# A change to a kernel

A Trainium2 kernel in raw Bass. Each change is traced through the code before it is run; then its result is given, and at the end why.

## The inputs

From the reference program:

~~~python
kernel_name = 'mk_gnn_resnorm_d1_gnn_r8_119b18'
_drawn_inputs = setup_inputs
def setup_inputs(seed: int=0):
    np.random.seed(seed)
    _w = jnp.asarray
    def _rec_inputs():
        import jax
        import jax.numpy as jnp
        _gk = jax.random.key(seed)
        x = -0.0003713 + 1 * jax.random.normal(jax.random.fold_in(_gk, 1), (12500, 128), jnp.float32)
        _s = jax.random.randint(jax.random.fold_in(_gk, 2), (100000,), 0, 12500, jnp.int32)
        _d = jax.random.randint(jax.random.fold_in(_gk, 3), (100000,), 0, 12500, jnp.int32)
        _loop = jnp.arange(12500, dtype=jnp.int32)
        src = jnp.concatenate([_s, _d, _loop])
        dst = jnp.concatenate([_d, _s, _loop])
        _o = jnp.argsort(dst, stable=True)
        src = src[_o]
        dst = dst[_o]
        edge_type_8 = jax.random.randint(jax.random.fold_in(_gk, 12), (212500,), 0, 8, jnp.int32)
        return (x, src, dst, edge_type_8)
    x, src, dst, edge_type_8 = _rec_inputs()
    def _L0_gnn_setup():
        import jax, jax.numpy as jnp
        import numpy as np
        N_NODES = 12500
        N_EDGES = 75000
        HID = 128
        N_ETYPES = 8
        key = jax.random.key(seed)
        ks = jax.random.split(key, 10)
        s = 1.0 / np.sqrt(HID)
        return {'h': jax.random.normal(ks[0], (N_NODES, HID), dtype=jnp.float32), 'edge_index': jax.random.randint(ks[1], (2, N_EDGES), 0, N_NODES, dtype=jnp.int64), 'edge_type': jax.random.randint(ks[2], (N_EDGES,), 0, N_ETYPES, dtype=jnp.int64), 'message_W': jax.random.uniform(ks[3], (N_ETYPES, HID, HID), jnp.float32, -s, s), 'message_b': jax.random.uniform(ks[4], (N_ETYPES, HID), jnp.float32, -s, s), 'gru_w_ih': jax.random.uniform(ks[5], (3 * HID, HID), jnp.float32, -s, s), 'gru_w_hh': jax.random.uniform(ks[6], (3 * HID, HID), jnp.float32, -s, s), 'gru_b_ih': jax.random.uniform(ks[7], (3 * HID,), jnp.float32, -s, s), 'gru_b_hh': jax.random.uniform(ks[8], (3 * HID,), jnp.float32, -s, s)}
    _L0_gnn_all = _L0_gnn_setup()
    _L0_gnn_in = {k: v for k, v in _L0_gnn_all.items() if k in ('message_W', 'message_b', 'gru_w_ih', 'gru_w_hh', 'gru_b_ih', 'gru_b_hh')}
    del _L0_gnn_all
    return {'x': x, 'src': src, 'dst': dst, 'edge_type_8': edge_type_8, 'L0_gnn_message_W': _L0_gnn_in['message_W'], 'L0_gnn_message_b': _L0_gnn_in['message_b'], 'L0_gnn_gru_w_ih': _L0_gnn_in['gru_w_ih'], 'L0_gnn_gru_w_hh': _L0_gnn_in['gru_w_hh'], 'L0_gnn_gru_b_ih': _L0_gnn_in['gru_b_ih'], 'L0_gnn_gru_b_hh': _L0_gnn_in['gru_b_hh']}
def setup_inputs(seed=0):
    import zlib
    import numpy as np
    out = dict(_drawn_inputs(seed))
    spreads = {}
    factors = {'L0_gnn_gru_b_ih': 4.308, 'L0_gnn_gru_b_hh': 5.666}
    for name, (base, spread) in spreads.items():
        noise = np.random.default_rng([zlib.crc32(name.encode()), seed]).standard_normal(out[name].shape)
        drawn = base * np.exp(spread * noise) if base else spread * noise
        out[name] = jnp.asarray(drawn.astype(out[name].dtype))
    for name, factor in factors.items():
        out[name] = (out[name] * factor).astype(out[name].dtype)
    return out
~~~

## The kernel

This version passes the check below. Parts that the changes do not touch are left out, as marked.

~~~python
from contextlib import ExitStack
import concourse.bass as bass
from concourse import mybir
P = 128
F32 = mybir.dt.float32
BF16 = mybir.dt.bfloat16
I32 = mybir.dt.int32
ALU = mybir.AluOpType
ACT = mybir.ActivationFunctionType
AX = mybir.AxisListType.X
EPS = 1e-5
NEWTON = 3
def gnn_kernel(nc, x, src, dst, etype, w_msg, b_msg, w_ih, w_hh, b_ih, b_hh, out):
    ds = bass.ds
    NODES, HID = x.shape
    EDGES = src.shape[0]
    TYPES = w_msg.shape[0]
    NODE_TILES = -(-NODES // P)
    NODE_LAST = NODES - (NODE_TILES - 1) * P
    GATE = 3 * HID
    SPAN = 16
    CODES = SPAN * TYPES
    WINDOW = 64
    LAG = 2
    EARLY = 11
    EARLY_GROUPS = (6, 6, 5)
    EARLY_START = (0, 6, 12)
    EARLY_ROUND = 17
    EARLY_TILES = EARLY * EARLY_ROUND
    EARLY_EDGES = EARLY_TILES * P
    ROW_TILES = 12
    ROW_EDGES = 1625
    ROW_SLOTS = ROW_TILES * P
    ROWS = -(-(EDGES - EARLY_EDGES) // ROW_EDGES)
    ROW_REST = EDGES - EARLY_EDGES - (ROWS - 1) * ROW_EDGES
    PACKED_TILES = ROWS * ROW_TILES
    GROUPS = (6, 5, 5)
    START = (0, 6, 11)
    ROUND = 16
    LAST_TILES = -(-ROW_REST // P)
    USED_TILES = (ROWS - 1) * ROW_TILES + LAST_TILES
    ROUNDS = EARLY + USED_TILES // ROUND
    PACKED_COLS = (ROUNDS - EARLY + 1) * ROUND
# ... lines 44 to 50 stand in the diff
    LAST_WINDOW_TILE = SPARE_TILE - GROUPS[2]
    LAST_ROW, LAST_ROW_SLOT = divmod(LAST_WINDOW_TILE, ROW_TILES)
    assert PACKED_TILES <= PACKED_COLS and SPARE_TILE == (ROUNDS - EARLY) * ROUND and LAST == NODE_TILES - 1 and HID == P
    assert GROUPS[1] < EARLY_GROUPS[1] and SPARE_SLOT < EARLY_ROUND and ROWS == LAST_ROW + 2 and LAST_ROW_SLOT * P >= 512
    LAST_BOUND = -1000.0 * (NODES + LAST_ROW) + LAST * P
    SAMPLE = 16
    FETCH_EVERY = 6
    FETCH_AHEAD, FETCH_BEHIND = 16, 8
    FETCH_ROUNDS = tuple(range(EARLY + FETCH_EVERY, LAST, FETCH_EVERY))
    SYNC_ROUNDS = tuple(range(EARLY + FETCH_EVERY + FETCH_EVERY // 2, LAST, FETCH_EVERY))
    FETCH_SLOT = (ROUND - 1) % ROW_TILES
    FETCH_STEP = FETCH_EVERY * ROUND // ROW_TILES
    FETCH_TILE = GROUPS[2] - 1
    assert FETCH_EVERY * ROUND % ROW_TILES == 0 and (FETCH_EVERY - 1) * (FETCH_AHEAD + FETCH_BEHIND) + FETCH_BEHIND == P
    REACH = (P + SPAN + SAMPLE) // SAMPLE
    GROUP_REACH = ((EARLY_GROUPS[0] - 1) * P + WINDOW - SPAN + SAMPLE) // SAMPLE
    SAMPLES = ROW_EDGES // SAMPLE + 1
    PART = ROW_EDGES + 2
    WIDE = (SAMPLES - 1 + GROUP_REACH) * SAMPLE + 1
    OVER = WIDE - ROW_EDGES
    LOOPS_MAX = 127
    STAGES = 7
    SRC_BITS, TYPE_BITS, NEXT_BITS = 14, 3, 4
    SHIFT = SRC_BITS + TYPE_BITS + NEXT_BITS
    assert NODES <= 1 << SRC_BITS and LOOPS_MAX < 1 << STAGES and OVER <= ROW_EDGES
    PIECE = ROW_EDGES // 6
    LOOSE = 96
    BLOCKS = -(-EDGES // (P * P))
    EDGE_TILES = -(-EDGES // P)
    FULL = EDGES // P - (BLOCKS - 1) * P
    REST = EDGES % P
    PAD_ROW = NODES + P
    ACC_ROWS = (NODE_TILES + 1) * P
    assert PAD_ROW < ACC_ROWS and NODES + WINDOW <= ACC_ROWS
    LOTS = (0, 36 * P, 57 * P, 78 * P, ACC_ROWS)
    N_MESSAGES_ZERO = 4
    PARTS = 3
    APPLIED = 3 * WINDOW
    TURNED = APPLIED + HID
    TYPE_ROW = 2 * TYPES
    HALF = P // 2
    assert TYPE_ROW + 2 * TYPES <= HALF == WINDOW
    NO_LOOP = float(TYPES)
    acc = nc.dram_tensor("message_rows", (ACC_ROWS, HID), F32, kind="Internal").ap()
    ctx = ExitStack()
    with ctx:
        def sb(name, shape, dt=F32):
            return ctx.enter_context(nc.sbuf_tensor(name, shape, dt))
        def pb(name):
            return ctx.enter_context(nc.psum_tensor(name, [P, 512], F32))
        def sem(name):
            return ctx.enter_context(nc.semaphore(name))
        src_T = sb("src_T", [P, TILES], I32)
        rel_T = sb("rel_T", [P, TILES])
        code_T = sb("code_T", [P, TILES])
        kinds_T = sb("kinds_T", [P, TILES, 2])
        first_early = sb("first_early", [1, EARLY_TILES], I32)
        offset_early = sb("offset_early", [1, EARLY_TILES], I32)
# ... lines 109 to 113 left out
        src_e, dst_e, type_e = [early_rows(n).bitcast(I32).rearrange("p (b e) -> p b e", e=P) for n in range(3)]
        src_f, type_f, rel_f = [early_rows(n).rearrange("p (b e) -> p b e", e=P) for n in range(3, 6)]
        work = sb("work", [P, WIDE + 4 * PART], I32)
        def part(n):
            a = WIDE + (n - 1) * PART
            return work[0:ROWS, 0:WIDE] if n == 0 else work[0:ROWS, a:a + PART]
        dst_row, src_row, type_row, keep_row, moves_row = [part(n) for n in range(5)]
        word_row = src_row
        src_words, rel_words, type_words, next_words = [part(n).bitcast(F32) for n in range(4)]
        keep_f, moves_f = part(3).bitcast(F32), part(4).bitcast(F32)
        shift_words = moves_row
        loops_words = work[0:1, WIDE:WIDE + ACC_ROWS // 2].bitcast(F32)
        loops_T = work[0:1, WIDE:WIDE + ACC_ROWS // 2].bitcast(BF16)
        assert ACC_ROWS // 2 <= 4 * PART
        first_packed = work[0:1, 0:PACKED_COLS]
        dst_before = sb("dst_before", [P, 1], I32)
        row_first = sb("row_first", [P, 1])
        row_kept = sb("row_kept", [P, 1])
        row_over = sb("row_over", [P, 1])
        row_bound = sb("row_bound", [P, 3], I32)
        row_tiles_first = sb("row_tiles_first", [P, ROW_TILES], I32)
        row_void = sb("row_void", [P, P])
        row_reach = sb("row_reach", [P, SAMPLES])
        row_group_reach = sb("row_group_reach", [P, SAMPLES])
        row_ahead = sb("row_ahead", [P, 3])
        bound = sb("bound", [1, EARLY], I32)
        early_ahead = sb("early_ahead", [1, EARLY])
        early_rise = sb("early_rise", [1, EARLY_TILES])
        N_BAD = 20
        extremes = sb("extremes", [P, N_BAD])
        bad = sb("bad", [P, N_BAD])
        bad_sum = sb("bad_sum", [1, 1])
        fits = sb("fits", [1, 1], I32)
        ident = sb("ident", [P, P])
        ones = sb("ones", [P, P])
        row0 = sb("row0", [P, P])
        earlier = sb("earlier", [P, P])
        iota_i = sb("iota_i", [P, CODES], I32)
        iota_f = sb("iota_f", [P, CODES])
        spare_i = sb("spare_i", [P, 1], I32)
        first_index = sb("first_index", [P, 1], I32)
        spare_f = sb("spare_f", [P, 1])
        spread = sb("spread", [1, P], BF16)
        w_type = sb("w_type", [P, TYPES, HID])
        b_type = sb("b_type", [P, HID])
        w_ih_rows = sb("w_ih_rows", [P, 3, HID])
        w_hh_rows = sb("w_hh_rows", [P, 3, HID])
        w_ih_T = sb("w_ih_T", [P, GATE])
        w_hh_T = sb("w_hh_T", [P, GATE])
        bi_row = sb("bi_row", [1, GATE])
        bh_row = sb("bh_row", [1, GATE])
        gate_bias = sb("gate_bias", [1, 512])
        bias_rest = sb("bias_rest", [1, 512])
        bias_part = [sb(f"bias_part{n}", [1, 512], BF16) for n in range(PARTS)]
        bias_parts = sb("bias_parts", [P, 512], BF16)
        rows012 = sb("rows012", [P, P], BF16)
        zeros_f = sb("zeros_f", [P, 512])
        messages_T = sb("messages_T", [P, ACC_ROWS])
# ... lines 172 to 178 stand in the diff
        b_wide = rows_second[:, 0:TYPES, :].rearrange("p t d -> p (t d)")
        node_mask = [sb(f"node_mask{c}", [P, n, WINDOW], BF16) for c, n in enumerate(EARLY_GROUPS)]
        type_mask = [sb(f"type_mask{c}", [P, n, HALF], BF16) for c, n in enumerate(EARLY_GROUPS)]
        onehot = [sb(f"onehot{c}", [P, n, CODES]) for c, n in enumerate(EARLY_GROUPS)]
        counts = sb("counts", [P, 3, WINDOW])
        loops = sb("loops", [1, P], BF16)
        loop_row = sb("loop_row", [1, 3, WINDOW])
        loop_counts = sb("loop_counts", [1, 3, WINDOW])
        END_COLS = WINDOW + HID
        last_sums = messages_T[:, 0:TYPES * END_COLS].rearrange("p (t n) -> p t n", t=TYPES)
        last_x_turned = messages_T[:, TYPES * END_COLS:TYPES * END_COLS + P]
        last_x_tile = messages_T[:, TYPES * END_COLS + P:TYPES * END_COLS + P + HID]
        last_messages = messages_T[:, LAST * P:(LAST + 1) * P]
        assert TYPES * END_COLS + P + HID <= (EARLY + 4) * P
        fetch_src = w_ih_rows[:, 0, :].bitcast(I32)
        fetch_index = bias_part[0][0:1, :].bitcast(I32).rearrange("o (s e) -> o s e", e=P)
        sync_index = bias_part[1][0:1, :].bitcast(I32).rearrange("o (s e) -> o s e", e=P)
        sync_room = w_hh_rows[:, 0, :]
        def sets(name, cols, dt=F32):
            return [sb(f"{name}{s}", [P, cols], dt) for s in range(2)]
        x_next = sb("x_next", [P, HID])
        x_turned = sb("x_turned", [P, P])
        x_T = sb("x_T", [P, P])
        messages = sb("messages", [P, P])
        x_tile = sets("x_tile", HID)
        out_tile = sets("out_tile", HID)
        t_y = sets("t_y", HID)
        rz = sets("rz", 2 * HID)
        t_rh = sets("t_rh", HID)
        t_pre = sets("t_pre", HID)
        t_n = sets("t_n", HID)
        t_d = sets("t_d", HID)
        t_zd = sets("t_zd", HID)
        t_h = sets("t_h", HID)
        stats = sets("stats", nc.vector.BN_STATS_DIM)
        mean_var = sets("mean_var", nc.vector.BN_AGGR_DIM)
        var_half = sets("var_half", 1)
        half_bits = sets("half_bits", 1, I32)
        root_a = sets("root_a", 1)
        rstd = sets("rstd", 1)
        G_COLS = BLOCKS * P
        g_src_T, g_type_T, g_dst_T, g_raw_f = [work[:, n * G_COLS:(n + 1) * G_COLS].bitcast(F32) for n in range(4)]
        g_raw = work[:, 3 * G_COLS:4 * G_COLS].rearrange("p (b e) -> p b e", e=P)
        g_square = [onehot[0][:, k, :] for k in range(EARLY_GROUPS[0])]
        g_idx = sb("g_idx", [P, 1], I32)
        g_col = sb("g_col", [P, 1])
        g_wide = g_square[0]
        g_types = sb("g_types", [P, TYPES])
        g_rows = t_h[1]
        g_rows_T = g_square[1]
        g_same = g_square[2]
        g_before = g_square[3]
        g_n = sb("g_n", [P, 1])
        g_first = sb("g_first", [P, 1])
        g_rise = sb("g_rise", [P, 1])
        g_row = sb("g_row", [P, 1], I32)
        g_msg = g_square[4]
        g_sum = g_square[5]
# ... lines 237 to 295 left out
        gathered = [sem(f"gathered{c}") for c in range(3)]
        gathered_ahead = [sem(f"gathered_ahead{c}") for c in range(3)]
        gathered_other = [sem(f"gathered_other{c}") for c in range(3)]
        gathered_last = [sem(f"gathered_last{k}") for k in range(ROUND + 1)]
        masks_ready = [sem(f"masks_ready{c}") for c in range(3)]
        onehot_ready = [sem(f"onehot_ready{c}") for c in range(3)]
        tiles_done = [sem(f"tiles_done{c}") for c in range(3)]
# ... lines 303 to 323 left out
        x_T_ready = sem("x_T_ready")
        messages_ready = sem("messages_ready")
        gates_ready = sem("gates_ready")
        rz_ready = sem("rz_ready")
        rh_ready = sem("rh_ready")
        pre_ready = sem("pre_ready")
        n_ready = sem("n_ready")
        d_ready = sem("d_ready")
        zd_ready = sem("zd_ready")
        h_ready = sem("h_ready")
        y_ready = sem("y_ready")
        stats_ready = sem("stats_ready")
        mv_ready = sem("mv_ready")
        root_steps = sem("root_steps")
        out_ready = sem("out_ready")
        out_stored = sem("out_stored")
        g_pad = sem("g_pad")
        g_raw_in = sem("g_raw_in")
        g_raw_f_ready = sem("g_raw_f_ready")
        g_turned = sem("g_turned")
        g_turned_copied = sem("g_turned_copied")
        g_bias_zero = sem("g_bias_zero")
        g_bias_in = sem("g_bias_in")
        g_idx_ready = sem("g_idx_ready")
        g_wide_ready = sem("g_wide_ready")
        g_gathered = sem("g_gathered")
        g_xt_ready = sem("g_xt_ready")
        g_xt_copied = sem("g_xt_copied")
        g_prod_ready = sem("g_prod_ready")
        g_step = sem("g_step")
        g_msg_ready = sem("g_msg_ready")
        g_sum_ready = sem("g_sum_ready")
        g_sum_copied = sem("g_sum_copied")
        g_added = sem("g_added")
        g_acc_in = sem("g_acc_in")
        g_acc_turned = sem("g_acc_turned")
        g_acc_copied = sem("g_acc_copied")
        block = ctx.enter_context(nc.Block())
        N_FILLED = 3
        ROOT_STEPS = 3 + 2 * NEWTON
        PACK = ("rise", "differ", "first", "keep", "wrong", "worst", "shift", "next", "kinds", "low", "word",
                *(f"{name}{b}" for b in range(STAGES) for name in ("moves", "moved")),
                "src", "type", "next_kind", "shifts", "rel")
        AT = {name: 6 * (n + 1) for n, name in enumerate(PACK)}
        N_CONSTS = 7
        N_ZEROED = 9
        DST_DMAS, ROW_DMAS, N_WEIGHTS = 7, 4, 9
        N_TURNED = 4
        FIELDS = 4
        CHUNKS = ROW_TILES // 4
        FIELD_STEPS = {(EARLY - 3 + n // 6, n // 2 % 3): (n, n + 1) for n in range(0, 12, 2)}
        G_TURNS = [(a, b0, min(4, BLOCKS - b0)) for a in range(3) for b0 in range(0, BLOCKS, 4)]
        offset_lots = [(row, a, min(row.shape[1], SPARE_TILE + 1 - a))
                       for row, a in ((gate_bias, 0), (bias_rest, 512), (bi_row, 1024))]
        assert offset_lots[-1][1] + offset_lots[-1][2] == SPARE_TILE + 1
        def sync_fetches(r):
            return isinstance(r, int) and r in SYNC_ROUNDS
# ... lines 381 to 387 stand in the diff
                                  skip_runtime_bounds_check_because="it is a product of comparisons")
        def early(r):
            return isinstance(r, int) and r < EARLY
        def groups(r):
            if early(r):
                return tuple((c, EARLY_GROUPS[c], EARLY_START[c]) for c in range(3))
            return tuple((c, GROUPS[c], START[c]) for c in range(3))
        def column(r, start):
            return r * EARLY_ROUND + start if early(r) else r * ROUND + (COLUMN + start)
        def packed(r, start):
            return r * ROUND + (start - EARLY * ROUND)
        def since(r, first):
            return not isinstance(r, int) or r >= first
        def of(j):
            return int(isinstance(j, int) and j == NODE_TILES - 1)
        def each_round(engine, body, packed_body):
            for r in range(EARLY + 1):
                body(r)
            with engine.Fori(EARLY + 1, LAST) as r:
                packed_body(r)
        def each_node_tile(engine, body):
            body(0)
            with engine.Fori(1, NODE_TILES) as j:
                body(j)
        def update_room(j):
            s = of(j)
            if isinstance(j, int) and j >= NODE_TILES - 2:
                return rz[s][:, HID:2 * HID], t_n[s], t_h[s]
            return gates[:, 2 * HID:3 * HID], gates[:, HID:2 * HID], gates[:, 0:HID]
        def gates_of(j):
            return turn if isinstance(j, int) and j == LAST else gates
        def x_tile_of(j):
            return last_x_tile if isinstance(j, int) and j == LAST - 1 else x_tile[of(j)]
        def rz_done(j):
            alone = NODE_TILES - 2
            return j + 1 + alone if isinstance(j, int) and j >= alone else (j + 1) * 2
        def wait_used(engine, semaphore, count):
            if not (isinstance(count, int) and count == 0):
                engine.wait_ge(semaphore, count)
        @block.sync
        def _(sp):
            def rows_of(values, a, b):
                return values[EARLY_EDGES + a * ROW_EDGES:EARLY_EDGES + b * ROW_EDGES].rearrange("(r c) -> r c", c=ROW_EDGES)
            def line(values, a, b):
                return values[a:b].rearrange("(p c) -> p c", p=1)
            def load_early(tile, values, block, done):
                n = min(P, EARLY_TILES - block * P)
                sp.dma_start(tile[0:n, block, :],
                             values[block * P * P:(block * P + n) * P].rearrange("(p e) -> p e", e=P)).then_inc(done, 16)
            whole, rest = ROWS - 1, EDGES - ROW_REST
            def load_rows(tile, values, done):
                sp.dma_start(tile[LOOSE:whole, 0:ROW_EDGES], rows_of(values, LOOSE, whole)).then_inc(done, 16)
                with nc.allow_non_contiguous_dma(reason="the edge that follows each row, once"):
                    sp.dma_start(tile[0:whole, ROW_EDGES:ROW_EDGES + 1],
                                 values[EARLY_EDGES + ROW_EDGES:EDGES:ROW_EDGES].rearrange("(r c) -> r c", c=1)).then_inc(done, 16)
                sp.dma_start(tile[whole:ROWS, 0:ROW_REST], line(values, rest, EDGES)).then_inc(done, 16)
            with nc.allow_non_contiguous_dma(reason="the indices of the first gather, once"):
                sp.dma_start(first_index[:, :], src[0:P].rearrange("(p c) -> p c", c=1)).then_inc(first_index_in, 16)
# ... lines 446 to 490 left out
            def sync_rows(r, behind):
                m, step = divmod(r - EARLY - FETCH_EVERY // 2 - 1, FETCH_EVERY)
                if m < 0 or m >= len(SYNC_ROUNDS) or behind and sync_fetches(r):
# ... lines 494 to 496 left out
                if step == 0 and not behind:
                    sp.wait_ge(sync_index_in[m % 2], (m // 2 + 1) * 16)
                    if m > 0:
                        sp.wait_ge(tiles_done[2], r)
# ... lines 501 to 515 left out
            with sp.If(flag):
# ... lines 517 to 542 left out
                for r in range(EARLY + 1, LAST):
# ... lines 544 to 549 left out
                    if fetches(r - 1) and m < len(FETCH_ROUNDS):
                        sp.wait_ge(tiles_done[2], r)
                        load_fetch_index(m)
                load_x(last, NODE_LAST)
                store_out(last - LAG - 1)
                load_x_tile(last - LAG)
                sp.dma_start(last_x_tile, x[(last - 1) * P:last * P, :]).then_inc(last_x_tile_in, 16)
                store_out(last - LAG)
                store_out(last - 1)
                store_out(last, NODE_LAST, 1)
                sp.wait_ge(out_stored, 16 * NODE_TILES)
            with sp.Else():
                def load_blocks(a, values):
                    sp.wait_ge(g_pad, a + 1)
                    whole = (BLOCKS - 1) * P * P
                    sp.dma_start(g_raw[:, 0:BLOCKS - 1, :],
                                 values[0:whole].rearrange("(b p e) -> p b e", p=P, e=P)).then_inc(g_raw_in, 16)
                    sp.dma_start(g_raw[0:FULL, BLOCKS - 1, :],
                                 values[whole:whole + FULL * P].rearrange("(p e) -> p e", e=P)).then_inc(g_raw_in, 16)
                    sp.dma_start(g_raw[FULL:FULL + 1, BLOCKS - 1, 0:REST],
                                 values[EDGES - REST:EDGES].rearrange("(p e) -> p e", p=1)).then_inc(g_raw_in, 16)
                for a, values in enumerate((src, etype, dst)):
                    load_blocks(a, values)
                sp.wait_ge(g_bias_zero, 1)
                sp.dma_start(b_wide[0:1, :], b_msg.rearrange("(o t) d -> o (t d)", o=1)).then_inc(g_bias_in, 16)
                sp.wait_ge(g_added, 16 * (EDGE_TILES + 1))
                def load_acc(j):
                    wait_used(sp, g_acc_copied, j)
                    sp.dma_start(g_acc[:, :], acc[ds(j * P, P), :]).then_inc(g_acc_in, 16)
                def finish(j, n=P):
                    load_x(j, n)
                    load_x_tile(j, n)
                    store_out(j, n)
                each_node_tile(sp, load_acc)
                load_bias()
                finish(0)
                with sp.Fori(1, NODE_TILES - 1) as j:
                    finish(j)
                finish(NODE_TILES - 1, NODE_LAST)
                sp.wait_ge(out_stored, 16 * NODE_TILES)
        @block.gpsimd
        def _(pool):
            nc.gpsimd.memset(ident[:], 0.0).then_inc(consts, 1)
            nc.gpsimd.memset(ones[:], 1.0).then_inc(consts, 1)
            nc.gpsimd.iota(iota_i[:], pattern=[[1, CODES]], base=0, channel_multiplier=0).then_inc(consts, 1)
            nc.gpsimd.iota(bound[:], pattern=[[P, EARLY]], base=-P * (LAG - 1), channel_multiplier=0).then_inc(consts, 1)
            nc.gpsimd.iota(row_bound[:], pattern=[[4 * P // ROUND, 3]], base=P * (EARLY - LAG + 1),
                           channel_multiplier=ROW_TILES * P // ROUND).then_inc(consts, 1)
            nc.gpsimd.iota(spare_i[:], pattern=[[0, 1]], base=NODES, channel_multiplier=1).then_inc(consts, 1)
            pool.wait_ge(consts, 6)
            nc.gpsimd.affine_select(out=ident[:], in_=ident[:], compare_op=ALU.not_equal, fill=1.0, base=0,
                                    pattern=[[-1, P]], channel_multiplier=1)
            nc.gpsimd.affine_select(out=earlier[:], in_=ones[:], compare_op=ALU.is_gt, fill=0.0, base=0,
                                    pattern=[[-1, P]], channel_multiplier=1).then_inc(consts, 1)
            def gather(to, index, done):
                nc.gpsimd.indirect_dma_start(
                    out=to, out_offset=None, in_=x[:, :],
# ... lines 607 to 623 stand in the diff
                               gathered_last[k] if r == LAST else (gathered_other if other(r) else gathered)[c])
            pool.wait_ge(first_index_in, 16)
            gather(rows[:, 0, :], first_index[:, 0:1], gathered[0])
            pool.wait_ge(src_ready, 1)
            for c, n, start in groups(0):
                gather_early(0, c, n - (c == 0), start + (c == 0))
            pool.wait_ge(src_ready, 2)
            for c, n, start in groups(1):
                gather_early(1, c, n, start)
            flag = load_flag(pool)
            with pool.If(flag):
                pool.wait_ge(src_ready, 3)
                for r in range(2, EARLY):
                    for c, n, start in groups(r):
                        gather_early(r, c, n, start)
                pool.wait_ge(fields_copied, CHUNKS)
                for r in range(EARLY, ROUNDS):
                    gather_packed(r)
                pool.wait_ge(tiles_done[2], FETCH_ROUNDS[-1] + 1)
                gather(rows[:, SPARE_SLOT, :], src_T[:, SPARE_COL:SPARE_COL + 1], gathered_last[SPARE_SLOT])
            with pool.Else():
                pool.wait_ge(messages_zero, N_MESSAGES_ZERO)
                nc.gpsimd.dma_start(acc.rearrange("(p r) d -> p (r d)", p=P), messages_T[:, :]).then_inc(g_added, 16)
                pool.wait_ge(g_added, 16)
                with pool.Fori(1, EDGE_TILES + 1) as due:
                    pool.wait_ge(fits_ready, 1)
                    pool.wait_ge(g_idx_ready, due)
                    nc.gpsimd.indirect_dma_start(
                        out=g_rows[:, :], out_offset=None, in_=x[:, :],
                        in_offset=bass.IndirectOffsetOnAxis(ap=g_idx[:, 0:1], axis=0),
                    ).then_inc(g_gathered, 16)
                    pool.wait_ge(fits_ready, 1)
                    pool.wait_ge(g_sum_copied, due)
                    nc.gpsimd.indirect_dma_start(
                        out=acc[:, :], out_offset=bass.IndirectOffsetOnAxis(ap=g_row[:, 0:1], axis=0),
                        in_=g_sum[:, :], in_offset=None, compute_op=ALU.add,
                    ).then_inc(g_added, 16)
                    pool.wait_ge(g_added, (due + 1) * 16)
        @block.scalar
        def _(act):
            def copy(to, value):
                return nc.scalar.activation(to, value, ACT.Copy)
            act.wait_ge(src0_in, 16)
            copy(src_f[:, 0, :], src_e[:, 0, :]).then_inc(src_f_ready, 1)
            act.wait_ge(src_turned, 1)
            copy(src_T[:, 0:EARLY_ROUND], turn[:, 0:EARLY_ROUND]).then_inc(src_ready, 1)
            copy(src_T[:, EARLY_ROUND:P], turn[:, EARLY_ROUND:P]).then_inc(src_ready, 1)
            with nc.allow_non_contiguous_dma(reason="the first dst of every early edge tile, once"):
                act.dma_start(first_early[0:1, :],
                              dst[0:EARLY_EDGES:P].rearrange("(p e) -> p e", p=1)).then_inc(first_in, 16)
            extra = EARLY_TILES - P
            act.wait_ge(early_src_in, 16)
            copy(src_f[0:extra, 1, :], src_e[0:extra, 1, :]).then_inc(src_f_ready, 1)
            act.wait_ge(src_turned, 2)
            copy(src_T[:, P:EARLY_TILES], agg[0][:, 0:extra]).then_inc(src_ready, 1)
            act.wait_ge(early_type_in, 32)
            copy(type_f[:, 0, :], type_e[:, 0, :])
# ... lines 681 to 704 left out
            def copy_sums(r, c):
                act.wait_ge(tiles_done[c], r + 1)
                wait_used(act, applied, r)
                last_window = isinstance(r, int) and r == LAST and c == 2
                to = last_sums[:, :, 0:WINDOW] if last_window else sums[:, :, c * WINDOW:(c + 1) * WINDOW]
                read = copy(to, agg[c][:, :].rearrange("p (n t) -> p t n", t=TYPES))
                if isinstance(r, int) and r == LAST:
# ... lines 712 to 775 left out
            def copy_field(n):
# ... lines 777 to 779 left out
                to = (src_T[:, EARLY_TILES:END], rel_T[:, EARLY_TILES:END],
# ... lines 781 to 803 left out
            def fetch_rows(r, behind):
                m, step = divmod(r - EARLY - 1, FETCH_EVERY)
                if m >= len(FETCH_ROUNDS) or behind and fetches(r):
# ... lines 807 to 814 left out
                for p, number in enumerate(numbers, a):
                    act.dma_start(rows[p:p + 1, SPARE_SLOT, :], x[ds(number, 1), :]).then_inc(fetched[m % 2], 16)
            def packed_round(r):
# ... lines 818 to 821 left out
                for c in range(3):
                    act.wait_ge(tiles_done[c], r + 1)
# ... lines 824 to 829 left out
            def last_round():
                r = LAST
# ... lines 832 to 851 left out
            with act.If(flag):
# ... lines 853 to 856 left out
                for r in range(EARLY + 1, LAST):
# ... lines 858 to 885 left out
        def _(dve):
# ... lines 887 to 910 left out
            nc.vector.memset(src_T[:, EARLY_TILES + PACKED_TILES:TILES], 0).then_inc(zeroed, 1)
# ... lines 912 to 968 left out
            first = first_early[0:1, :].rearrange("p (i k) -> p i k", k=EARLY_ROUND)
            off = offset_early[0:1, :].rearrange("p (i k) -> p i k", k=EARLY_ROUND)
            for a, n in zip(EARLY_START, EARLY_GROUPS):
# ... lines 972 to 1020 left out
            def small_masks(r):
                wait_used(dve, counted, r)
                for c, n, start in groups(r):
                    cols, wide = ds(column(r, start), n), SPAN if early(r) else WINDOW
# ... lines 1025 to 1034 left out
            def make_onehot(r, c):
                n, start = (EARLY_GROUPS[c], EARLY_START[c]) if early(r) else (GROUPS[c], START[c])
                wait_used(dve, tiles_done[c], r)
                nc.vector.tensor_tensor(
                    onehot[c][:, 0:n, :], code_T[:, ds(column(r, start), n)].unsqueeze(2).broadcast_to([P, n, CODES]),
                    codes[:, 0:CODES].unsqueeze(1).broadcast_to([P, n, CODES]),
                    ALU.is_equal).then_inc(onehot_ready[c], 1)
            def first_nodes(r):
                firsts = first_early if early(r) else first_packed
                return [nc.values_load(firsts[0:1, ds(column(r, start) if early(r) else packed(r, start), 1)],
# ... lines 1045 to 1071 left out
            def loop_x(j):
                last = isinstance(j, int) and j >= LAST - 1
# ... lines 1074 to 1076 left out
                if last and j == LAST:
# ... lines 1078 to 1080 left out
                for t in range(TYPES):
                    done = nc.vector.scalar_tensor_tensor(out=to[:, t, :], in0=turn[:, 0:P], scalar=t - NO_LOOP, in1=values,
# ... lines 1083 to 1208 left out
            def number_packed():
# ... lines 1210 to 1216 left out
                first = first_packed[0:1, 0:SPARE_TILE].rearrange("p (i k) -> p i k", k=ROUND)
                off = offset_packed[0:1, 0:SPARE_TILE].rearrange("p (i k) -> p i k", k=ROUND)
                for a, n in zip(START, GROUPS):
# ... lines 1220 to 1234 left out
            def mark_last_tile():
                cols, k = slice(SPARE_COL, SPARE_COL + 1), GROUPS[1]
# ... lines 1237 to 1247 left out
                dve.wait_ge(tiles_done[1], EARLY)
# ... lines 1249 to 1303 left out
            def last_round():
                r = LAST
# ... lines 1306 to 1349 left out
            with dve.Else():
# ... lines 1351 to 1355 left out
                for c in range(2):
                    dve.wait_ge(gathered_ahead[c], EARLY_GROUPS[c] * 16)
# ... lines 1358 to 1362 left out
                with dve.Fori(0, EDGE_TILES) as i:
# ... lines 1364 to 1392 left out
                    assert done[0] + 1 == STEPS
# ... lines 1394 to 1397 left out
        def _(pe):
# ... lines 1399 to 1404 left out
                nc.tensor.transpose(bank[:, P:EARLY_TILES], values[0:extra, 1, :], ident[0:extra, 0:extra]).then_inc(done, 1)
            pe.wait_ge(src_f_ready, 2)
            nc.tensor.transpose(agg[0][:, 0:extra], src_f[0:extra, 1, :], ident[0:extra, 0:extra]).then_inc(src_turned, 1)
            pe.wait_ge(rel_ready, 1)
            turn_early(agg[1], rel_f, turned)
            pe.wait_ge(type_f_ready, 1)
            turn_early(agg[2], type_f, turned)
            pe.wait_ge(bad_ready, 1)
            nc.tensor.matmul(cnt[:, 0:N_BAD], ones[:, :], bad[:, :], start=True, stop=True).then_inc(bad_summed, 1)
            pe.wait_ge(weights_in, N_WEIGHTS * 16)
            for bank, w, places in ((gates, w_ih_rows, (1, 2, 0)), (msg, w_hh_rows, (0, 1, 2))):
                for a, to in enumerate(places):
                    last = nc.tensor.transpose(bank[:, to * P:(to + 1) * P], w[:, a, :], ident[:, :])
                last.then_inc(turned, 1)
            pe.wait_ge(turned_copied, N_TURNED)
            pe.wait_ge(zeroed, N_ZEROED)
            pe.wait_ge(offset_ready, 1)
            def offsets(r):
                if isinstance(r, int) and r == EARLY:
                    pe.wait_ge(packed_offset_ready, 4)
                offs = []
                if early(r):
                    for c, n, start in groups(r):
                        _, group = nc.values_load_multi_w_load_instructions(
                            offset_early[0:1, ds(column(r, start), n)], engines=[pe.engine], min_val=0, max_val=WINDOW - SPAN,
                            skip_runtime_bounds_check_because="checked on the chip before this path is taken")
                        offs.append(group)
                    return offs
                _, every = nc.values_load_multi_w_load_instructions(
                    offset_packed[0:1, ds(packed(r, 0), ROUND)], engines=[pe.engine], min_val=0, max_val=WINDOW - SPAN,
                    skip_runtime_bounds_check_because="checked on the chip before this path is taken")
                for c, n, start in groups(r):
                    offs.append((0, *every[start + 1:start + n]))
                if isinstance(r, int) and r == LAST:
                    _, spare = nc.values_load_multi_w_load_instructions(
                        offset_packed[0:1, ds(SPARE_TILE, 1)], engines=[pe.engine], min_val=0, max_val=WINDOW - SPAN,
                        skip_runtime_bounds_check_because="checked on the chip before this path is taken")
                    offs.append(spare)
                return offs
            def count_tiles(r, offs):
                if r == 0:
                    pe.wait_ge(banks_zero, 1)
                for c, n, start in groups(r):
                    pe.wait_ge(masks_ready[c], r + 1)
                    if early(r):
                        for k in range(n):
                            last = nc.tensor.matmul(cnt[0:HALF, ds(offs[c][k] + c * WINDOW, SPAN)], type_mask[c][:, k, :],
                                                    node_mask[c][:, k, 0:SPAN], start=False, stop=True, skip_group_check=True)
                        continue
                    for k in range(0, n, 2):
                        m = min(2, n - k)
                        last = nc.tensor.matmul(cnt[0:m * HALF, c * P:c * P + m * WINDOW],
                                                type_mask[c][:, k:k + m, :].rearrange("p k t -> p (k t)"),
                                                node_mask[c][:, k:k + m, :].rearrange("p k n -> p (k n)"),
                                                start=k == 0, stop=True, skip_group_check=True)
                if isinstance(r, int) and r == LAST:
                    pe.wait_ge(last_tile_ready, 2)
                    last = nc.tensor.matmul(cnt[0:HALF, 2 * P:2 * P + WINDOW], type_mask[1][:, GROUPS[1], :],
# ... lines 1463 to 1473 stand in the diff
                    pe.wait_ge(sums_copied[c], r)
                pe.wait_ge(onehot_ready[c], r + 1)
                ahead = isinstance(r, int) and r in (1, 2)
                place = (rows, rows_second, rows_third)[r] if ahead else rows_other if other(r) else rows
                if ahead:
                    pe.wait_ge(gathered_ahead[c], r * n * 16)
                elif r < LAST:
                    pe.wait_ge((gathered_other if other(r) else gathered)[c], landed(r, c) * 16)
                for k in range(n):
                    if r == LAST:
                        pe.wait_ge(gathered_last[start + k], 16)
                    tile_rows = place[:, start + k, :]
                    if fetches(r) and c == 2 and k == FETCH_TILE:
                        m, tile_rows = (r - EARLY) // FETCH_EVERY - 1, rows[:, SPARE_SLOT, :]
                        pe.wait_ge(fetched[m % 2], (m // 2 + 1) * P * 16)
                    elif sync_fetches(r) and c == 2 and k == FETCH_TILE:
                        m, tile_rows = (r - EARLY) // FETCH_EVERY - 1, sync_room
                        pe.wait_ge(sync_fetched[m % 2], (m // 2 + 1) * P * 16)
                    last = nc.tensor.matmul(agg[c][:, ds(offs[c][k] * TYPES, CODES)],
                                            tile_rows,
                                            onehot[c][:, k, :], start=False, stop=True, skip_group_check=True)
                if isinstance(r, int) and r == LAST and c == 2:
                    pe.wait_ge(last_tile_ready, 3)
                    pe.wait_ge(gathered_last[SPARE_SLOT], 16)
                    last = nc.tensor.matmul(agg[2][:, ds(offs[3][0] * TYPES, CODES)], rows[:, SPARE_SLOT, :],
                                            onehot[1][:, GROUPS[1], :], start=False, stop=True, skip_group_check=True)
                last.then_inc(tiles_done[c], 1)
            def wait_loops(r):
                pe.wait_ge(loop_x_ready, r - (EARLY - 1))
                if since(r, EARLY + 1):
                    pe.wait_ge(messages_ready, r - 1)
            def apply_weights(r):
                loops_too = since(r, EARLY)
                pe.wait_ge(sums_copied[2], r + 1)
                if r < EARLY or r == LAST - 1:
                    pe.wait_ge(counts_copied, r + 1)
                if loops_too:
                    wait_loops(r)
                if r < EARLY + 1:
                    wait_used(pe, added, r)
                cols = TURNED if loops_too else APPLIED
                for t in range(TYPES):
                    nc.tensor.matmul(msg[:, 0:cols], w_type[:, t, :], sums[:, t, 0:cols], start=t == 0, stop=False,
                                     skip_group_check=True)
                nc.tensor.matmul(msg[:, 0:APPLIED], b_type[:, :], counts[:, :, :].rearrange("p c n -> p (c n)"),
                                 start=False, stop=True, skip_group_check=True).then_inc(applied, 1)
            def turn_x(j):
                pe.wait_ge(x_in, (j + 1) * 16)
                pe.wait_ge(counts_copied, j + 1)
                nc.tensor.transpose(xt, x_next[:, :], ident[:, :]).then_inc(xt_ready, 1)
            def spread_loops(r):
                pe.wait_ge(loops_ready, r - (EARLY - 1))
                if isinstance(r, int) and r == EARLY:
                    pe.wait_ge(codes_ready, 2)
                    pe.wait_ge(offset_added, len(offset_lots))
                    pe.wait_ge(fields_copied, FIELDS * CHUNKS)
                elif r >= LAST:
                    pe.wait_ge(loop_x_ready, r - EARLY)
                nc.tensor.matmul(turn[:, 0:P], spread[:, :], loops[:, :], start=True, stop=True).then_inc(spread_done, 1)
            def gates_from_x(j):
                bank, x_lhs = gates_of(j), x_T[:, :]
                if isinstance(j, int) and j == LAST:
# ... lines 1536 to 1543 left out
                if not (isinstance(j, int) and j == LAST):
                    pe.wait_ge(x_T_ready, j + 1)
                nc.tensor.matmul(bank[:, HID:4 * HID], x_lhs, w_hh_T[:, :], start=False, stop=False)
            def gates_from_messages(j):
                pe.wait_ge(messages_ready, j + 1)
                value = last_messages if isinstance(j, int) and j == LAST else messages[:, :]
# ... lines 1550 to 1598 left out
            def last_round():
                r = LAST
# ... lines 1601 to 1635 left out
            with pe.If(flag):
                for r in range(EARLY + 1):
                    round_(r)
                for r in range(EARLY + 1, LAST):
# ... lines 1640 to 1697 left out
~~~

## The check

Each version is built for the chip and then run in the instruction-level simulator with its race detector on. The run must end, and the outputs must be finite and agree with the reference within bounds. A version can fail by a data race, a semaphore race, a deadlock, NaN or inf, wrong values, a read of memory that it has not written, or a refusal by the build. The simulator fills memory that was never written with NaN and refuses most reads of bytes that still belong to an earlier tile. The race detector takes semaphore waits and drains, with what follows from them, as order. Queue order serves between TensorE's matmuls and transposes, except in the row-tile case below; on another engine it does not order a compute instruction's write after an earlier compute instruction's read, whatever the distance. It also counts as data races, when nothing orders them, two engines on one PSUM bank and 32-partition quadrant, reads included; two matmuls from different row tiles of one tiling mode into one bank and quadrant; and two Pool instructions in which different Q7 cores both read or both write the same 16 partitions, the cores being counted from each operand's start partition. A wait on an engine's compute instruction covers its earlier compute instructions. Most reads of SBUF or PSUM bytes last written under another tensor's name are refused, padding included.

## Change 1, to the kernel above

~~~diff
--- before.py
+++ after.py
@@ -44,7 +44,7 @@
     TILES = EARLY_TILES + PACKED_COLS
     LAST = ROUNDS - 1
     COLUMN = EARLY_TILES - EARLY * ROUND
-    assert (LAST - EARLY) % 2 == 0
+    assert LAST % 2 == 1
     SPARE_TILE = USED_TILES - 1
     SPARE_COL = EARLY_TILES + SPARE_TILE
     SPARE_SLOT = ROUND
@@ -172,7 +172,7 @@
         rows = sb("rows", [P, EARLY_ROUND, HID])
         rows_second = kinds_T[:, EARLY_TILES:TILES, :].rearrange("p t a -> p (t a)")[:, 0:EARLY_ROUND * HID].rearrange(
             "p (k d) -> p k d", d=HID)
-        rows_other = sb("rows_other", [P, ROUND, HID])
+        rows_other = sb("rows_other", [P, EARLY_ROUND, HID])
         THIRD = ACC_ROWS - EARLY_ROUND * P
         assert THIRD >= LOTS[3]
         rows_third = messages_T[:, THIRD:ACC_ROWS].rearrange("p (k d) -> p k d", d=HID)
@@ -381,7 +381,7 @@
         def fetches(r):
             return isinstance(r, int) and r in FETCH_ROUNDS
         def other(r):
-            return r > EARLY and (r - EARLY) % 2 == 1
+            return r > 3 and r % 2 == 0
         def load_flag(engine):
             engine.wait_ge(fits_ready, 1)
             return nc.values_load(fits[0:1, 0:1], engines=[engine.engine], min_val=0, max_val=1,
@@ -607,17 +607,18 @@
                     in_offset=bass.IndirectOffsetOnAxis(ap=index, axis=0),
                 ).then_inc(done, 16)
             def gather_early(r, c, n, start):
-                if r >= 3:
-                    pool.wait_ge(tiles_done[c], 1 if r == 3 else r)
+                if r >= 3 and r != 4:
+                    pool.wait_ge(tiles_done[c], 1 if r == 3 else r - 1)
                 if r == 2:
                     pool.wait_ge(gathered_ahead[c], n * 16)
                 for k in range(start, start + n):
                     column = r * EARLY_ROUND + k
-                    gather((rows, rows_second, rows_third)[r if r < 3 else 0][:, k, :], src_T[:, column:column + 1],
-                           (gathered_ahead if r in (1, 2) else gathered)[c])
+                    place = rows_other if other(r) else (rows, rows_second, rows_third)[r if r < 3 else 0]
+                    gather(place[:, k, :], src_T[:, column:column + 1],
+                           (gathered_ahead if r in (1, 2) else gathered_other if other(r) else gathered)[c])
             def gather_packed(r):
                 for c, n, start in groups(r):
-                    pool.wait_ge(tiles_done[c], r if r == EARLY else r - 1)
+                    pool.wait_ge(tiles_done[c], r - 1)
                     for k in range(start, start + n - (c == 2 and (fetches(r) or sync_fetches(r)))):
                         a = column(r, k)
                         gather((rows_other if other(r) else rows)[:, k, :], src_T[:, a:a + 1],
@@ -1463,11 +1464,8 @@
                                             node_mask[1][:, GROUPS[1], :], start=False, stop=True, skip_group_check=True)
                 last.then_inc(counted, 1)
             def landed(r, c):
-                if r < EARLY:
-                    return max(1, r - 1) * EARLY_GROUPS[c]
-                alike = range(EARLY + other(r), r + 1, 2)
-                left_out = sum(fetches(q) or sync_fetches(q) for q in alike) if c == 2 else 0
-                return (0 if other(r) else (EARLY - 2) * EARLY_GROUPS[c]) + len(alike) * GROUPS[c] - left_out
+                alike = [q for q in range(r + 1) if q not in (1, 2) and other(q) == other(r)]
+                return sum(EARLY_GROUPS[c] if q < EARLY else GROUPS[c] - (c == 2 and (fetches(q) or sync_fetches(q))) for q in alike)
             def sum_tiles(r, c, offs):
                 _, n, start = groups(r)[c]
                 if r > 0:
~~~

### Trace

1. The diff by hunk.
 - The assert becomes `LAST % 2 == 1`.
 - `rows_other` grows from 16 to 17 slots of 128 fp32.
 - `other(r)` becomes true for even rounds from 4 on.
 - `gather_early` gets new waits on `tiles_done[c]`, may write `rows_other`, and may increment `gathered_other[c]`.
 - `gather_packed` waits for `r - 1` at every r, r = EARLY included.
 - `landed(r, c)` is recomputed by enumerating rounds. It feeds PE's waits on `gathered` and `gathered_other`.

2. Constants. EDGES = 212500, EARLY_TILES = 187 and EARLY_EDGES = 23936, so 188564 edges remain. ROWS = 117, ROW_REST = 64, LAST_TILES = 1, USED_TILES = 1393, ROUNDS = 11 + 87 = 98 and LAST = 97. The new assert holds (97 is odd). `FETCH_ROUNDS` is 17, 23, ..., 95, all odd. `SYNC_ROUNDS` is 20, 26, ..., all even. For packed rounds the old `other` was true at 12, 14, ..., 96 and the new one is true at the same rounds. Only rounds 4, 6, 8 and 10 change buffer.

3. Shape. Does every early slot fit `rows_other`? Early groups start at 0, 6, 12 with sizes 6, 6, 5, so the highest slot is 16. The new tensor has slots 0 to 16. The old one would have lacked slot 16. Growth is 512 bytes per partition. Some allocations stand in left-out lines, so the total cannot be formed. The visible ones, with `sums` taken at 8·320 fp32, come to about 205 KB against about 212,800 bytes. A refusal is not shown, though some risk remains.

4. Buffers over the early rounds. Round 0 uses `rows`, 1 `rows_second`, 2 `rows_third`, 3 `rows`, 4 `rows_other`, 5 `rows`, 6 `rows_other`, and so on to 9 `rows` and 10 `rows_other`. On PE, `place = (rows, rows_second, rows_third)[r] if ahead else rows_other if other(r) else rows` gives the same table: `ahead` covers 1 and 2, and `other(0)` is False. Writer and reader agree.

5. Write after read, early. `tiles_done[c]` reaches r+1 when group c of round r completes.
 - Round 3 waits for 1, so round 0 has been read from `rows`.
 - Round 4 waits for nothing. Its target has had no gather before it, and no printed line reads or writes `rows_other` earlier. Names defined above it, such as `early_rows`, are evaluated before the tensor exists, so they cannot alias it. Aliases in the left-out lines after it cannot be judged.
 - Round 5 waits for 4, so round 3 is done.
 - Round 6 waits for 5, so round 4 is done.
 - Round 10 waits for 9, so round 8 is done.
 Each wait names the previous user of the same buffer.

6. The boundary to packed rounds. Groups become 0..5, 6..10 and 11..15. Slot 11 moves from group 1 to group 2. Could round 11, group 2 overwrite slot 11 while round 9, group 1 still reads it? Its own wait covers only `tiles_done[2] >= 10`. Pool runs `groups(r)` in order, however, and has already passed `tiles_done[1] >= 10` for group 1 of the same round, so round 9's group 1 has finished. Round 12 into `rows_other` has the same form: `tiles_done[1] >= 11` precedes group 2 and covers round 10's slot 11. Closed by the preceding wait on the same queue.

7. Slot 16 of `rows`. Its last early reader is now round 9, group 2, where it was round 10. The scalar queue's row fetches into `SPARE_SLOT` begin in the packed rounds. Their waits are partly left out, but the earlier end of use only loosens what they need. Slot 16 of `rows_other` is used by rounds 4 to 10 only. The final spare gather still waits on `tiles_done[2]` for `FETCH_ROUNDS[-1] + 1` = 96.

8. Counts in `landed`, in gathers.
 - r = 0: [0], so 6 for c = 0. Issued: one by hand plus n-1 = 5.
 - r = 3: [0, 3], 12.
 - r = 4: [4], 6 on `gathered_other`.
 - r = 5: [0, 3, 5], 18.
 - r = 10: [4, 6, 8, 10], 24.
 - r = 11, c = 1: five early rounds of 6 plus 5 = 35. Pool issues rounds 0, 3, 5, 7, 9 and 11 on `gathered[1]`, also 35.
 - r = 12, c = 1: 24 + 5 = 29 on `gathered_other[1]`, matching.
 - r = 17, c = 2: early 5·5 = 25, rounds 11, 13, 15 give 15, and round 17 gives 4, so 44. Pool also leaves one out in round 17.
 - r = 20, c = 2: 4·5 = 20, rounds 12 to 18 give 20, and round 20 gives 4, so 44, with the sync tile left out on both sides.
 - r = 96, c = 0: 24 + 43·6 = 282, matching.
 - LAST does not call `landed`. It uses `gathered_last[k]`.

9. Semaphore mixing. The Trainium skill's DMA page warns that two DMAs in flight sharing a semaphore can let a count pass before the earlier data has landed. Can round 5 increment `gathered[c]` while PE's round 3 wait is pending? Round 5 is issued after `tiles_done[c] >= 4`, and PE's round 3 matmuls follow its full wait. Round 6 against round 4 on `gathered_other` has `tiles_done[c] >= 5`, with the same closure. Rounds 3 and 4 may overlap, but they use different semaphores. Round 11 follows round 9 and round 12 follows round 10. Gathers of one group share a semaphore, yet PE waits for the whole group count, so no intermediate value serves as a test.

10. Index reads. Round 4 reads `src_T` columns 68 to 84, written by the copy before `src_ready` 2, and Pool has waited for 3. Rounds 8 to 10 reach column 186, covered by `src_ready` 3. Packed columns stay behind `fields_copied >= CHUNKS`, which is unchanged.

11. Deadlock. Round r's gather needs PE round r-2 or older, and PE round r needs gathers up to r. Pool blocked at round 5 on round 3 is freed by gathers already issued. At round 11, Pool waits on `fields_copied`, which depends on engine work around rounds 8 and 9. The gathers for rounds up to 10 are already queued by then, so no cycle forms. The order of the waits is looser than before.

12. Other path and operands. Before the flag only rounds 0 and 1 are gathered, and neither changed, so the fallback is unaffected. Gather operands keep the shape [128, 128] fp32. All rounds passed to `other` here come from Python ranges, so parity is evaluated at build.

13. Weighing. No fault was found. The riskiest new access is round 4's unguarded gather into `rows_other`, which rests on that tensor's freshness. Next comes slot 11 at rounds 11 and 12, closed by the preceding `tiles_done[1]` wait. What remains is 512 bytes of space and unseen uses of `rows_other`. The forecast is a pass.

Verdict before the run: it passes the check (chance of passing: 87 in 100).

### Result

The version passed the check.

## Why change 1 passed

A near version deadlocked:

~~~text
DeadlockException: Deadlock detected!
simulate(): machine quiescent with 9 timeline(s) still parked — deadlock:
  Core 0: PL waits for PE, PE waits for PL.
  The program has branches, so an instruction said to be still to come may never run.
  Core 0: PL is stuck at I-13814 (RegisterMove, just before kernel.py:605): tiles_done2 (Sem188) is 20 and must be >= 21. PE I-41589 (Matmult, kernel.py:1490) would add 1, but comes 8 instructions after I-41560, where PE is stuck; 77 more instructions would add to it.
[cut]
~~~

From that version to this one:

~~~diff
--- before.py
+++ after.py
@@ -1466,5 +1466,5 @@
             def landed(r, c):
                 alike = [q for q in range(r + 1) if q not in (1, 2) and other(q) == other(r)]
-                return sum(EARLY_GROUPS[c] if q < EARLY else GROUPS[c] - (c == 2 and fetches(q)) for q in alike)
+                return sum(EARLY_GROUPS[c] if q < EARLY else GROUPS[c] - (c == 2 and (fetches(q) or sync_fetches(q))) for q in alike)
             def sum_tiles(r, c, offs):
                 _, n, start = groups(r)[c]
~~~

The count most easily broken is `landed`, which PE uses to wait for gathers, since `other` now starts at round 4. Pool issues one gather fewer in group 2 whenever `fetches(r) or sync_fetches(r)`. The passing `landed` subtracts the same one, through `(c == 2 and (fetches(q) or sync_fetches(q)))`.

The near version subtracts only for `fetches(q)`. Round 20 is the first in `SYNC_ROUNDS`. There Pool has issued 4·5 + 4·5 + 4 = 44 gathers on `gathered_other[2]`, worth 704, while that `landed` asks for 45, worth 720. PE therefore never completes group 2 of round 20. Pool still issues round 21 after `tiles_done[2]` reaches 20, then stops at round 22, whose wait is `r - 1` = 21. The message shows exactly this: `tiles_done2` is 20 and must be at least 21. It does not name PE's wait; the wait on `gathered_other[2]` is the likely one. The next increment of that semaphore belongs to round 22, so the two engines wait on each other.

The rule comes from the code: a wait must ask for no more than what is issued before the waiter's own progress is needed. Buffer reuse holds because each gather from round 5 on waits for `r - 1`, meaning round r-2, the previous user, has been read.

The trace in hindsight. Step 8 decided it: it recounts `landed` against Pool's issues, and its 44 for round 20, group 2 is the number the near version misses by one. Steps 5 and 6 close buffer reuse, including slot 11, which changes group. 

Steps 3, 5, 7 and 11 rested partly on left-out lines. The pass settles, for the build and simulator, the space doubt of step 3, unseen uses of `rows_other` before round 4, the row fetches into `SPARE_SLOT`, and the cycle through `fields_copied`. Nothing here was run on a chip.

To carry over. When rounds are redistributed between two buffers with separate semaphores, recount each cumulative wait against the issued increments at the first round of every kind that leaves one out, and check that each buffer's next writer waits for its previous reader.
